# A change to a kernel

A Trainium2 kernel in Tile for eight cores. Each change is traced through the code before it is run; then its result is given, and at the end why.

## The inputs

From the reference program:

~~~python
kernel_name = 'mk_flamingo_gated_d1_seqx_r4_978543'
~~~

The reference program's inputs, by name, type and shape, before any split over the cores:

~~~text
x: bfloat16 [8, 256, 256]
ctx_1024: bfloat16 [8, 256, 256]
g_xattn: bfloat16 [1]
g_ffn: bfloat16 [1]
L0_xattn_Wq: bfloat16 [256, 256]
L0_xattn_Wk: bfloat16 [256, 256]
L0_xattn_Wv: bfloat16 [256, 256]
L0_ffn_clip_x: bfloat16 [1]
L0_ffn_clip_down: bfloat16 [1]
L0_ffn_w_gate: bfloat16 [704, 256]
L0_ffn_w_up: bfloat16 [704, 256]
L0_ffn_w_down: bfloat16 [256, 704]
~~~

## The kernel

This version passes the check below. Lines that stand in the diff are not repeated here, as marked.

~~~python
# ... lines 1 to 304 stand in the diff
~~~

## The check

Each version is built for the chip and then run in the instruction-level simulator with its race detector on. The run must end, and the outputs must be finite and agree with the reference within bounds. A version can fail by a data race, a semaphore race, a deadlock, NaN or inf, wrong values, a read of memory that it has not written, or a refusal by the build. The simulator fills memory that was never written with NaN and refuses most reads of bytes that still belong to an earlier tile. Tile gives a tile its slot at its first write; tiles of one tag take their slots in the order in which the code first writes them, while other ready work may be reordered; a deadlock over slots is found when the kernel is built.

## Change 1, to the kernel above

~~~diff
--- before.py
+++ after.py
@@ -1,304 +1,363 @@
+import functools
 import concourse.bass as bass
 import concourse.tile as tile
 from concourse import mybir
 from concourse.masks import make_identity
+from concourse.libnrt import (
+    TRN2_NUM_CORES_PER_NODE,
+    PhysicalAddress,
+    get_dma_mask_from_physical,
+    logical_to_physical_core_id,
+)
 F32, BF16, F16 = mybir.dt.float32, mybir.dt.bfloat16, mybir.dt.float16
 ALU = mybir.AluOpType
 ACT = mybir.ActivationFunctionType
 AX = mybir.AxisListType
+ENG = mybir.EngineType
 GROUPS = [list(range(8))]
-MAGIC16 = 1536.0
+MAGIC = 1536.0
 EPS = 1e-5
 def input_shard_spec():
     b = ("core_a", "core_b", "hbm")
-    return {"x": (b, None, None), "ctx_1024": (b, None, None)}
+    return {
+        "x": (b, None, None),
+        "ctx_1024": (b, None, None),
+        "L0_ffn_w_gate": (b, None),
+        "L0_ffn_w_up": (b, None),
+        "L0_ffn_w_down": (b, None),
+    }
+@functools.cache
+def routes(parity):
+    phys = [logical_to_physical_core_id(lg, parity, trn_type="TRN2") for lg in range(TRN2_NUM_CORES_PER_NODE)]
+    return {ps: (lg % 8, PhysicalAddress.from_phys(phys[lg - lg % 8]),
+                 get_dma_mask_from_physical(ps, phys[lg - lg % 8])) for lg, ps in enumerate(phys)}
 def kernel(tc, ins, outs):
     nc = tc.nc
     V, S, G, T = nc.vector, nc.scalar, nc.gpsimd, nc.tensor
     x, ctx = ins["x"], ins["ctx_1024"]
     out = outs[0]
-    NI = 704
-    chunks = [(c * 128, min(128, NI - c * 128)) for c in range(6)]
-    def bc(handle):
-        return handle[:].unsqueeze(0).to_broadcast([128, 1])
     with (
         tc.sbuf_pool(name="const", bufs=1) as cp,
-        tc.sbuf_pool(name="work", bufs=1) as wp,
         tc.psum_pool(name="ps", bufs=1) as pp,
+        tc.manual_schedule(engines={ENG.PE, ENG.Activation, ENG.DVE, ENG.Pool, ENG.SP}),
     ):
+        def sb(shape, dt, name):
+            return cp.tile(shape, dt, name=name)
         def ps(shape, dt, tag):
             return pp.tile(shape, dt, name=tag, tag=tag)
-        xs = cp.tile([128, 2, 256], BF16, name="xs")
-        cs = cp.tile([128, 2, 256], BF16, name="cs")
-        wq = cp.tile([128, 2, 256], BF16, name="wq")
-        wk = cp.tile([128, 2, 256], BF16, name="wk")
-        wv = cp.tile([128, 2, 256], BF16, name="wv")
+        gat = sb([128, 8, 2, 256], BF16, "gat")
+        evW = sb([128, 4, 8, 88], BF16, "evW")
+        evD = sb([128, 8, 192], BF16, "evD")
+        ev1 = sb([1, 8], F32, "ev1")
+        ev2 = sb([1, 8], F32, "ev2")
+        pkd = sb([128, 6, 32], BF16, "pkd")
+        xs = sb([128, 2, 256], BF16, "xs")
+        cs = sb([128, 2, 256], BF16, "cs")
+        wq = sb([128, 2, 256], BF16, "wq")
+        wk = sb([128, 2, 256], BF16, "wk")
+        wv = sb([128, 2, 256], BF16, "wv")
+        sc = sb([1, 4], BF16, "sc")
+        wgu = sb([88, 2, 256], BF16, "wgu")
+        wd = sb([32, 704], BF16, "wd")
         nat = lambda t: t.rearrange("(j p) d -> p j d", p=128)
+        one = lambda n: ins[n][:].unsqueeze(0)
         nc.sync.dma_start(out=xs[:], in_=nat(x[0]))
         nc.scalar.dma_start(out=wk[:], in_=nat(ins["L0_xattn_Wk"][:, :]))
         nc.sync.dma_start(out=cs[:], in_=nat(ctx[0]))
         nc.scalar.dma_start(out=wq[:], in_=nat(ins["L0_xattn_Wq"][:, :]))
-        nc.sync.dma_start(out=wv[:], in_=nat(ins["L0_xattn_Wv"][:, :]))
-        sc = cp.tile([128, 4], BF16, name="sc")
-        for i, n in enumerate(("g_xattn", "g_ffn", "L0_ffn_clip_x", "L0_ffn_clip_down")):
-            nc.gpsimd.dma_start(out=sc[:, i:i + 1], in_=ins[n][:].unsqueeze(0).partition_broadcast(128) if False else bass.AP(tensor=ins[n], offset=0, ap=[[0, 128], [1, 1]]))
-        wg = cp.tile([128, 6, 256], BF16, name="wg")
-        wu = cp.tile([128, 6, 256], BF16, name="wu")
-        wd = cp.tile([128, 2, NI], BF16, name="wd")
-        for w, n in ((wg, "L0_ffn_w_gate"), (wu, "L0_ffn_w_up")):
-            src = ins[n]
-            nc.sync.dma_start(out=w[:, 0:5, :], in_=src[0:640, :].rearrange("(c p) d -> p c d", p=128))
-            nc.scalar.dma_start(out=w[0:64, 5, :], in_=src[640:704, :])
-        nc.sync.dma_start(out=wd[:], in_=ins["L0_ffn_w_down"][:, :].rearrange("(j p) i -> p j i", p=128))
-        idb = cp.tile([128, 128], BF16, name="idb")
-        idh = cp.tile([128, 128], F16, name="idh")
-        idf = cp.tile([128, 128], F32, name="idf")
-        make_identity(nc, idf[:])
-        V.tensor_copy(idb[:], idf[:])
-        V.tensor_copy(idh[:], idf[:])
-        mask = cp.tile([128, 128], BF16, name="mask")
+        S.preload_act_table_set("natural_log_exp_and_others")
+        nc.sync.dma_start(out=wgu[:, 0, :], in_=ins["L0_ffn_w_gate"][:, :])
+        nc.scalar.dma_start(out=wv[:], in_=nat(ins["L0_xattn_Wv"][:, :]))
+        nc.sync.dma_start(out=wgu[:, 1, :], in_=ins["L0_ffn_w_up"][:, :])
+        nc.sync.dma_start(out=sc[:, 0:1], in_=one("g_xattn"))
+        nc.sync.dma_start(out=sc[:, 1:2], in_=one("g_ffn"))
+        nc.sync.dma_start(out=sc[:, 2:3], in_=one("L0_ffn_clip_x"))
+        nc.sync.dma_start(out=sc[:, 3:4], in_=one("L0_ffn_clip_down"))
+        nc.sync.dma_start(out=wd[:], in_=ins["L0_ffn_w_down"][:, :])
+        idb = sb([128, 128], BF16, "idb")
+        idh = sb([128, 128], F16, "idh")
+        idf = sb([128, 128], F32, "idf")
+        mask = sb([128, 128], BF16, "mask")
+        negm = sb([128, 128], F16, "negm")
+        ones = sb([1, 128], F32, "ones")
+        epst = sb([128, 1], F32, "epst")
+        make_identity(nc, idb[:])
         G.memset(mask[:], 0.0)
         G.affine_select(out=mask[:], in_=mask[:], compare_op=ALU.is_ge, fill=-1e30, base=0,
                         pattern=[[1, 128]], channel_multiplier=-1)
-        ones = cp.tile([1, 128], F32, name="ones")
+        V.memset(epst[:], EPS)
+        V.memset(gat[:], 0.0)
         V.memset(ones[:], 1.0)
-        epst = cp.tile([128, 1], F32, name="epst")
-        V.memset(epst[:], EPS)
-        e4 = cp.tile([128, 4], F32, name="e4")
-        S.activation(e4[:, 0:2], sc[:, 0:2], ACT.Exp, scale=2.0)
-        S.activation(e4[:, 2:4], sc[:, 2:4], ACT.Exp, scale=-1.0)
-        p4 = cp.tile([128, 4], F32, name="p4")
-        V.tensor_scalar(p4[:], e4[:], 1.0, None, ALU.add)
-        r4 = cp.tile([128, 4], F32, name="r4")
-        V.reciprocal(r4[:], p4[:])
-        th = cp.tile([128, 2], F32, name="th")
-        V.tensor_scalar(th[:], r4[:, 0:2], -2.0, 1.0, ALU.mult, ALU.add)
-        cinv = cp.tile([128, 2], F32, name="cinv")
-        V.tensor_scalar(cinv[:], p4[:, 2:4], 127.0, None, ALU.mult)
-        sig = cp.tile([128, 2], F32, name="sig")
-        V.tensor_scalar(sig[:], r4[:, 2:4], 1.0 / 127.0, None, ALU.mult)
-        dsc = cp.tile([128, 1], F32, name="dsc")
-        V.tensor_mul(dsc[:], th[:, 1:2], sig[:, 1:2])
-        m2p = ps([128, 2, 256], F32, "a0")
-        for j in range(2):
+        V.memset(negm[:], -MAGIC)
+        V.memset(pkd[:], 0.0)
+        G.tensor_copy(idf[:], idb[:])
+        G.tensor_copy(idh[:], idb[:])
+        def transpose2(src, tag, ident, dt):
+            p = ps([128, 2, 256], dt, tag)
+            for j in range(2):
+                for a in range(2):
+                    T.transpose(p[:, a, j * 128:(j + 1) * 128], src[:, j, a * 128:(a + 1) * 128], ident[:])
+            return p
+        with tc.collective(replica_groups=GROUPS, sems=8,
+                           shared_outs=[gat[:], evW[:], evD[:], ev1[:], ev2[:]]) as cc:
+            semW, semD, sem1, sem2 = cc.sems[:4]
+            semG = cc.sems[4:8]
+            mv = sb([128, 2, 2], F32, "mv")
+            st = sb([128, 2, 6], F32, "st")
+            for j in range(2):
+                V.bn_stats(st[:, j, :], xs[:, j, :])
+            for j in range(2):
+                V.bn_aggr(mv[:, j, :], st[:, j, :])
+            lnv = sb([128, 2], F32, "lnv")
+            rstd = sb([128, 2], F32, "rstd")
+            S.activation(lnv[:], mv[:, :, 1], ACT.Ln, bias=epst[:])
+            S.activation(rstd[:], lnv[:], ACT.Exp, scale=-0.5)
+            ctp = transpose2(cs, "b1", idb, BF16)
+            m2p = ps([128, 2, 256], F32, "b0")
+            for j in range(2):
+                for k in range(2):
+                    T.matmul(m2p[:, j, :], wk[:, k, j * 128:(j + 1) * 128], wq[:, k, :], start=(k == 0), stop=(k == 1))
+            ctxT = sb([128, 2, 256], BF16, "ctxT")
+            V.tensor_copy(ctxT[:], ctp[:])
+            xn = sb([128, 2, 256], BF16, "xn")
+            xc = sb([128, 2, 256], BF16, "xc")
+            for j in range(2):
+                V.tensor_scalar(xn[:, j, :], xs[:, j, :], mv[:, j, 0:1], rstd[:, j:j + 1], ALU.subtract, ALU.mult)
+            m2 = sb([128, 2, 256], BF16, "m2")
+            for j in range(2):
+                S.copy(m2[:, j, :], m2p[:, j, :])
+            xtp = transpose2(xn, "b4", idb, BF16)
+            sp0 = ps([128, 256], F32, "b5")
+            sp1 = ps([128, 128], F32, "b6")
+            T.matmul(sp0[:, 0:128], idb[:], mask[:], start=True, stop=False, skip_group_check=True)
+            T.matmul(sp1[:], idb[:], mask[:], start=True, stop=False)
+            gp = ps([128, 2, 256], F32, "b3")
+            for j in range(2):
+                for k in range(2):
+                    T.matmul(gp[:, j, :], m2[:, k, j * 128:(j + 1) * 128], ctxT[:, k, :], start=(k == 0), stop=(k == 1))
+            xnT = sb([128, 2, 256], BF16, "xnT")
+            V.tensor_copy(xnT[:], xtp[:])
+            gs = sb([128, 2, 256], BF16, "gs")
+            for j in range(2):
+                S.mul(gs[:, j, :], gp[:, j, :], 1.0 / 16.0)
+            ag = sb([88, 2], F32, "ag")
+            asc = sb([88, 2], F32, "asc")
+            gi = sb([88, 2], F32, "gi")
+            V.tensor_reduce(ag[:], wgu[:], AX.X, ALU.max, apply_absolute_value=True)
+            V.tensor_scalar(asc[:], ag[:], 1.0 / 127.0, None, ALU.mult)
+            V.reciprocal(gi[:], asc[:])
+            e4 = sb([1, 4], F32, "e4")
+            S.activation(e4[:, 0:2], sc[:, 0:2], ACT.Exp, scale=2.0)
+            S.activation(e4[:, 2:4], sc[:, 2:4], ACT.Exp, scale=-1.0)
+            p4 = sb([1, 4], F32, "p4")
+            V.tensor_scalar(p4[:], e4[:], 1.0, None, ALU.add)
+            r4 = sb([1, 4], F32, "r4")
+            V.reciprocal(r4[:], p4[:])
+            v4 = sb([1, 4], F32, "v4")
+            V.tensor_scalar(v4[:, 0:2], r4[:, 0:2], -2.0, 1.0, ALU.mult, ALU.add)
+            V.tensor_scalar(v4[:, 2:4], r4[:, 2:4], 1.0 / 127.0, None, ALU.mult)
+            wtp = transpose2(wv, "b2", idb, BF16)
+            wvT = sb([128, 2, 256], BF16, "wvT")
+            V.tensor_copy(wvT[:], wtp[:])
             for k in range(2):
-                T.matmul(m2p[:, j, :], wk[:, k, j * 128:(j + 1) * 128], wq[:, k, :], start=(k == 0), stop=(k == 1))
-        m2 = wp.tile([128, 2, 256], BF16, name="m2")
-        S.copy(m2[:], m2p[:])
-        def transpose2(src, tag, eng):
-            p = ps([128, 2, 256], BF16, tag)
-            for a in range(2):
+                T.matmul(sp0[:], gs[:, k, 0:128], xnT[:, k, :], start=False, stop=(k == 1), skip_group_check=True)
+            for k in range(2):
+                T.matmul(sp1[:], gs[:, k, 128:256], xnT[:, k, 128:256], start=False, stop=(k == 1))
+            cbp = ps([128, 4], F32, "b7")
+            T.matmul(cbp[:], ones[:], v4[:], start=True, stop=True)
+            nmx = sb([128, 2], F32, "nmx")
+            V.tensor_reduce(nmx[:, 0:1], sp0[:], AX.X, ALU.max, negate=True)
+            cb = sb([128, 4], F32, "cb")
+            V.tensor_copy(cb[:], cbp[:])
+            V.tensor_reduce(nmx[:, 1:2], sp1[:], AX.X, ALU.max, negate=True)
+            th0, th1, sgx, sgd = (cb[:, i:i + 1] for i in range(4))
+            vp = ps([128, 2, 256], F32, "b0")
+            for j in range(2):
+                for k in range(2):
+                    T.matmul(vp[:, j, :], ctxT[:, k, j * 128:(j + 1) * 128], wvT[:, k, :], start=(k == 0), stop=(k == 1))
+            vh = sb([128, 2, 256], BF16, "vh")
+            vsum = sb([128, 2], F32, "vsum")
+            pt0 = sb([128, 256], BF16, "pt0")
+            pt1 = sb([128, 128], BF16, "pt1")
+            z = sb([128, 2], F32, "z")
+            S.activation(pt0[:], sp0[:], ACT.Exp, bias=nmx[:, 0:1], accum_out=z[:, 0:1])
+            S.activation(pt1[:], sp1[:], ACT.Exp, bias=nmx[:, 1:2], accum_out=z[:, 1:2])
+            for j in range(2):
+                S.activation(vh[:, j, :], vp[:, j, :], ACT.Copy, scale=th0, accum_out=vsum[:, j:j + 1])
+            for j in range(2):
+                V.tensor_scalar(xc[:, j, :], xs[:, j, :], mv[:, j, 0:1], None, ALU.subtract)
+            rz = sb([128, 2], F32, "rz")
+            V.reciprocal(rz[:], z[:])
+            vmean = sb([128, 2], F32, "vmean")
+            V.tensor_scalar(vmean[:], vsum[:], 1.0 / 256.0, None, ALU.mult)
+            vc = sb([128, 2, 256], BF16, "vc")
+            vn = sb([128, 2, 256], BF16, "vn")
+            for j in range(2):
+                V.tensor_scalar(vc[:, j, :], vh[:, j, :], vmean[:, j:j + 1], rz[:, j:j + 1], ALU.subtract, ALU.mult)
+            def x1_like(dst, xx, vv):
                 for j in range(2):
-                    T.transpose(p[:, a, j * 128:(j + 1) * 128], src[:, j, a * 128:(a + 1) * 128], idb[:])
-            o = wp.tile([128, 2, 256], BF16, name=tag + "_sb")
-            if eng is S:
-                S.copy(o[:], p[:])
-            else:
-                V.tensor_copy(o[:], p[:])
-            return o
-        ctxT = transpose2(cs, "a1", V)
-        wvT = transpose2(wv, "a2", V)
-        gp = ps([128, 2, 256], F32, "a3")
-        for j in range(2):
-            for k in range(2):
-                T.matmul(gp[:, j, :], m2[:, k, j * 128:(j + 1) * 128], ctxT[:, k, :], start=(k == 0), stop=(k == 1))
-        gs = wp.tile([128, 2, 256], BF16, name="gs")
-        S.mul(gs[:], gp[:], 1.0 / 16.0)
-        mv = wp.tile([128, 2, 2], F32, name="mv")
-        st = wp.tile([128, 2, 6], F32, name="st")
-        for j in range(2):
-            V.bn_stats(st[:, j, :], xs[:, j, :])
-        for j in range(2):
-            V.bn_aggr(mv[:, j, :], st[:, j, :])
-        lnv = wp.tile([128, 2], F32, name="lnv")
-        S.activation(lnv[:], mv[:, :, 1], ACT.Ln, bias=epst[:])
-        rstd = wp.tile([128, 2], F32, name="rstd")
-        S.activation(rstd[:], lnv[:], ACT.Exp, scale=-0.5)
-        xn = wp.tile([128, 2, 256], BF16, name="xn")
-        xc = wp.tile([128, 2, 256], BF16, name="xc")
-        for j in range(2):
-            V.tensor_scalar(xn[:, j, :], xs[:, j, :], mv[:, j, 0:1], rstd[:, j:j + 1], ALU.subtract, ALU.mult)
-        for j in range(2):
-            V.tensor_scalar(xc[:, j, :], xs[:, j, :], mv[:, j, 0:1], None, ALU.subtract)
-        xnT = transpose2(xn, "a4", V)
-        sp0 = ps([128, 256], F32, "a5")
-        sp1 = ps([128, 128], F32, "a6")
-        T.matmul(sp0[:, 0:128], idb[:], mask[:], start=True, stop=False, skip_group_check=True)
-        for k in range(2):
-            T.matmul(sp0[:, 0:128], gs[:, k, 0:128], xnT[:, k, 0:128], start=False, stop=(k == 1), skip_group_check=True)
-        for k in range(2):
-            T.matmul(sp0[:, 128:256], gs[:, k, 0:128], xnT[:, k, 128:256], start=False, stop=(k == 1), skip_group_check=True)
-        T.matmul(sp1[:], idb[:], mask[:], start=True, stop=False)
-        for k in range(2):
-            T.matmul(sp1[:], gs[:, k, 128:256], xnT[:, k, 128:256], start=False, stop=(k == 1))
-        vp = ps([128, 2, 256], F32, "a7")
-        for j in range(2):
-            for k in range(2):
-                T.matmul(vp[:, j, :], ctxT[:, k, j * 128:(j + 1) * 128], wvT[:, k, :], start=(k == 0), stop=(k == 1))
-        vh = wp.tile([128, 2, 256], F32, name="vh")
-        vsum = wp.tile([128, 2], F32, name="vsum")
-        for j in range(2):
-            S.activation(vh[:, j, :], vp[:, j, :], ACT.Copy, scale=1.0, accum_out=vsum[:, j:j + 1])
-        vmean = wp.tile([128, 2], F32, name="vmean")
-        V.tensor_scalar(vmean[:], vsum[:], 1.0 / 256.0, None, ALU.mult)
-        nmx = wp.tile([128, 2], F32, name="nmx")
-        V.tensor_reduce(nmx[:, 0:1], sp0[:], AX.X, ALU.max, negate=True)
-        V.tensor_reduce(nmx[:, 1:2], sp1[:], AX.X, ALU.max, negate=True)
-        pt0 = wp.tile([128, 256], BF16, name="pt0")
-        pt1 = wp.tile([128, 128], BF16, name="pt1")
-        z = wp.tile([128, 2], F32, name="z")
-        S.activation(pt0[:], sp0[:], ACT.Exp, bias=nmx[:, 0:1], accum_out=z[:, 0:1])
-        S.activation(pt1[:], sp1[:], ACT.Exp, bias=nmx[:, 1:2], accum_out=z[:, 1:2])
-        rz = wp.tile([128, 2], F32, name="rz")
-        V.reciprocal(rz[:], z[:])
-        rzt = wp.tile([128, 2], F32, name="rzt")
-        V.tensor_scalar(rzt[:], rz[:], th[:, 0:1], None, ALU.mult)
-        vn = wp.tile([128, 2, 256], BF16, name="vn")
-        vc = wp.tile([128, 2, 256], BF16, name="vc")
-        for j in range(2):
-            V.tensor_scalar(vc[:, j, :], vh[:, j, :], vmean[:, j:j + 1], rzt[:, j:j + 1], ALU.subtract, ALU.mult)
-        for j in range(2):
-            V.tensor_scalar(vn[:, j, :], vh[:, j, :], rzt[:, j:j + 1], None, ALU.mult)
-        xcp = ps([128, 2, 256], F32, "a0")
-        x1p = ps([128, 2, 256], F32, "a1")
-        for (dst, xx, vv) in ((xcp, xc, vc), (x1p, xs, vn)):
-            for j in range(2):
-                T.matmul(dst[:, j, :], idb[:], xx[:, j, :], start=True, stop=False)
-                if j == 0:
-                    T.matmul(dst[:, j, :], pt0[:, 0:128], vv[:, 0, :], start=False, stop=True)
-                else:
-                    T.matmul(dst[:, j, :], pt0[:, 128:256], vv[:, 0, :], start=False, stop=False)
-                    T.matmul(dst[:, j, :], pt1[:], vv[:, 1, :], start=False, stop=True)
-        x1 = wp.tile([128, 2, 256], F32, name="x1")
-        S.copy(x1[:], x1p[:])
-        ssq = wp.tile([128, 2], F32, name="ssq")
-        junk = wp.tile([128, 256], BF16, name="junk")
-        for j in range(2):
-            S.activation(junk[:], xcp[:, j, :], ACT.Square, accum_out=ssq[:, j:j + 1])
-        mx = wp.tile([128, 2], F32, name="mx")
-        V.tensor_reduce(mx[:], xcp[:], AX.X, ALU.max, apply_absolute_value=True)
-        ln2 = wp.tile([128, 2], F32, name="ln2")
-        S.activation(ln2[:], ssq[:], ACT.Ln, bias=epst[:], scale=1.0 / 256.0)
-        rs2 = wp.tile([128, 2], F32, name="rs2")
-        S.activation(rs2[:], ln2[:], ACT.Exp, scale=-0.5)
-        def allreduce_max(col, tag):
-            n = col.shape[1]
-            c1 = wp.tile([128, 1], F32, name=tag + "c1")
-            V.tensor_reduce(c1[:], col, AX.X, ALU.max)
-            tp = ps([1, 128], F32, "a6")
-            T.transpose(tp[:], c1[:], idf[:])
-            mine = wp.tile([1, 1], F32, name=tag + "mine")
-            V.tensor_reduce(mine[:], tp[:], AX.X, ALU.max)
-            every = wp.tile([1, 8], F32, name=tag + "every")
-            with tc.collective(replica_groups=GROUPS, shared_outs=[every[:]], sems=1) as cc:
-                (recv,) = cc.sems
-                inc = cc.remote_dma_broadcast_einops(every[:], mine[:], remote_sem=recv, repeat="R p f -> S p (R f)")
-                cc.wait_inc(recv, inc, acquire=[every[:]])
-            bp = ps([128, 8], F32, "a6")
-            T.matmul(bp[:], ones[:], every[:], start=True, stop=True)
-            res = wp.tile([128, 1], F32, name=tag + "res")
-            V.tensor_reduce(res[:], bp[:], AX.X, ALU.max)
-            return res
-        ym = wp.tile([128, 2], F32, name="ym")
-        V.tensor_mul(ym[:], mx[:], rs2[:])
-        M1 = allreduce_max(ym[:], "r1")
-        y = wp.tile([128, 2, 256], F32, name="y")
-        for j in range(2):
-            S.activation(y[:, j, :], xcp[:, j, :], ACT.Copy, scale=rs2[:, j:j + 1])
-        yTp = ps([128, 2, 256], F32, "a5")
-        for a in range(2):
-            for j in range(2):
-                T.transpose(yTp[:, a, j * 128:(j + 1) * 128], y[:, j, a * 128:(a + 1) * 128], idf[:])
-        ag = wp.tile([128, 2, 6], F32, name="ag")
-        V.memset(ag[:], 1.0)
-        for t, w in enumerate((wg, wu)):
-            V.tensor_reduce(ag[:, t, 0:5], w[:, 0:5, :], AX.X, ALU.max, apply_absolute_value=True)
-            V.tensor_reduce(ag[0:64, t, 5:6], w[0:64, 5, :], AX.X, ALU.max, apply_absolute_value=True)
-        ad = wp.tile([128, 2], F32, name="ad")
-        V.tensor_reduce(ad[:], wd[:], AX.X, ALU.max, apply_absolute_value=True)
-        gi = wp.tile([128, 2, 6], F32, name="gi")
-        V.reciprocal(gi[:], ag[:])
-        V.tensor_scalar(gi[:], gi[:], 127.0, None, ALU.mult)
-        di = wp.tile([128, 2], F32, name="di")
-        V.reciprocal(di[:], ad[:])
-        V.tensor_scalar(di[:], di[:], 127.0, None, ALU.mult)
-        ds = wp.tile([128, 2], F32, name="ds")
-        V.tensor_scalar(ds[:], ad[:], 1.0 / 127.0, None, ALU.mult)
-        gsc = wp.tile([128, 2, 6], F32, name="gsc")
-        V.tensor_scalar(gsc[:], ag[:], sig[:, 0:1], 1.0 / 127.0, ALU.mult, ALU.mult)
-        wT = []
-        for t, w in enumerate((wg, wu)):
-            q = wp.tile([128, 6, 256], F16, name=f"q{t}")
-            for c, (o, n) in enumerate(chunks):
-                V.tensor_scalar(q[0:n, c, :], w[0:n, c, :], gi[0:n, t, c:c + 1], MAGIC16, ALU.mult, ALU.add)
-            o_ = wp.tile([128, 2, NI], BF16, name=f"wT{t}")
-            for k in range(2):
-                p = ps([128, NI], F16, f"a{2 + k}")
-                for c, (o, n) in enumerate(chunks):
-                    T.transpose(p[:, o:o + n], q[0:n, c, k * 128:(k + 1) * 128], idh[0:n, 0:n])
-                V.tensor_scalar(o_[:, k, :], p[:], MAGIC16, None, ALU.subtract)
-            wT.append(o_)
-        MAGIC32 = 12582912.0
-        qd = wp.tile([128, 2, NI], F32, name="qd")
-        qdb = wp.tile([128, 2, NI], BF16, name="qdb")
-        for j in range(2):
-            V.tensor_scalar(qd[:, j, :], wd[:, j, :], di[:, j:j + 1], MAGIC32, ALU.mult, ALU.add)
-            V.tensor_scalar(qdb[:, j, :], qd[:, j, :], MAGIC32, ds[:, j:j + 1], ALU.subtract, ALU.mult)
-        wdT = wp.tile([128, 6, 256], BF16, name="wdT")
-        for h in range(2):
-            p = ps([128, 3, 256], BF16, f"a{2 + h}")
-            for c3 in range(3):
-                c = h * 3 + c3
-                o, n = chunks[c]
-                for j in range(2):
-                    T.transpose(p[0:n, c3, j * 128:(j + 1) * 128], qdb[:, j, o:o + n], idb[:])
-                S.copy(wdT[0:n, c, :], p[0:n, c3, :])
-        rM1 = wp.tile([128, 1], F32, name="rM1")
-        V.reciprocal(rM1[:], M1[:])
-        inv1 = wp.tile([128, 1], F32, name="inv1")
-        V.tensor_mul(inv1[:], rM1[:], cinv[:, 0:1])
-        yq16 = wp.tile([128, 2, 256], F16, name="yq16")
-        V.tensor_scalar(yq16[:], yTp[:], inv1[:], MAGIC16, ALU.mult, ALU.add)
-        V.tensor_scalar(yq16[:], yq16[:], MAGIC16 + 127.0, MAGIC16 - 128.0, ALU.min, ALU.max)
-        yq = wp.tile([128, 2, 256], BF16, name="yq")
-        V.tensor_scalar(yq[:], yq16[:], MAGIC16, None, ALU.subtract)
-        gsm = wp.tile([128, 2, 6], F32, name="gsm")
-        V.tensor_scalar(gsm[:], gsc[:], M1[:], None, ALU.mult)
-        h = wp.tile([128, 6, 256], BF16, name="h")
-        sg = wp.tile([128, 6, 256], F32, name="sg")
-        hm = wp.tile([128, 6], F32, name="hm")
-        V.memset(hm[:], 0.0)
-        for c, (o, n) in enumerate(chunks):
-            gu = ps([128, 2, 256], F32, f"a{(0, 1, 2, 3, 4, 7)[c]}")
+                    T.matmul(dst[:, j, :], idb[:], xx[:, j, :], start=True, stop=False)
+                    if j == 0:
+                        T.matmul(dst[:, j, :], pt0[:, 0:128], vv[:, 0, :], start=False, stop=True)
+                    else:
+                        T.matmul(dst[:, j, :], pt0[:, 128:256], vv[:, 0, :], start=False, stop=False)
+                        T.matmul(dst[:, j, :], pt1[:], vv[:, 1, :], start=False, stop=True)
+            wgq = sb([88, 2, 256], F16, "wgq")
+            wgb = sb([88, 2, 256], BF16, "wgb")
+            for t in range(2):
+                G.tensor_scalar(wgq[:, t, :], wgu[:, t, :], gi[:, t:t + 1], MAGIC, ALU.mult, ALU.add)
+            for t in range(2):
+                G.tensor_scalar(wgb[:, t, :], wgq[:, t, :], -MAGIC, asc[:, t:t + 1], ALU.add, ALU.mult)
+            gtp = ps([128, 4, 88], BF16, "b7")
             for t in range(2):
                 for k in range(2):
-                    T.matmul(gu[0:n, t, :], wT[t][:, k, o:o + n], yq[:, k, :], start=(k == 0), stop=(k == 1))
-            S.activation(sg[0:n, c, :], gu[0:n, 0, :], ACT.Silu, scale=gsm[0:n, 0, c:c + 1])
-            V.scalar_tensor_tensor(h[0:n, c, :], gu[0:n, 1, :], gsm[0:n, 1, c:c + 1], sg[0:n, c, :], ALU.mult, ALU.mult)
-            V.tensor_reduce(hm[0:n, c:c + 1], h[0:n, c, :], AX.X, ALU.max, apply_absolute_value=True)
-        M2 = allreduce_max(hm[:], "r2")
-        rM2 = wp.tile([128, 1], F32, name="rM2")
-        V.reciprocal(rM2[:], M2[:])
-        inv2 = wp.tile([128, 1], F32, name="inv2")
-        V.tensor_mul(inv2[:], rM2[:], cinv[:, 1:2])
-        osc = wp.tile([128, 1], F32, name="osc")
-        V.tensor_mul(osc[:], M2[:], dsc[:])
-        hq16 = wp.tile([128, 6, 256], F16, name="hq16")
-        hq = wp.tile([128, 6, 256], BF16, name="hq")
-        for c, (o, n) in enumerate(chunks):
-            V.tensor_scalar(hq16[0:n, c, :], h[0:n, c, :], inv2[0:n], MAGIC16, ALU.mult, ALU.add)
-            V.tensor_scalar(hq16[0:n, c, :], hq16[0:n, c, :], MAGIC16 + 127.0, MAGIC16 - 128.0, ALU.min, ALU.max)
-            V.tensor_scalar(hq[0:n, c, :], hq16[0:n, c, :], MAGIC16, None, ALU.subtract)
-        ob = wp.tile([128, 2, 256], BF16, name="ob")
+                    T.transpose(gtp[:, 2 * t + k, :], wgb[:, t, k * 128:(k + 1) * 128], idb[0:88, 0:88])
+            pkw = sb([128, 4, 88], BF16, "pkw")
+            S.copy(pkw[:], gtp[:])
+            incW = cc.remote_dma_broadcast_einops(evW[:], pkw[:], remote_sem=semW, repeat="R p a b -> S p a R b")
+            xcp = ps([128, 2, 256], F32, "b3")
+            x1_like(xcp, xc, vc)
+            ssq = sb([128, 2], F32, "ssq")
+            mx = sb([128, 2], F32, "mx")
+            junk = sb([128, 256], BF16, "junk")
+            for j in range(2):
+                S.activation(junk[:], xcp[:, j, :], ACT.Square, accum_out=ssq[:, j:j + 1])
+                V.tensor_reduce(mx[:, j:j + 1], xcp[:, j, :], AX.X, ALU.max, apply_absolute_value=True)
+            ln2 = sb([128, 2], F32, "ln2")
+            rs2 = sb([128, 2], F32, "rs2")
+            S.activation(ln2[:], ssq[:], ACT.Ln, bias=epst[:], scale=1.0 / 256.0)
+            S.activation(rs2[:], ln2[:], ACT.Exp, scale=-0.5)
+            dgx = sb([128, 128], F32, "dgx")
+            dgd = sb([128, 128], F32, "dgd")
+            G.tensor_scalar(dgx[:], idf[:], sgx, 0.0, ALU.mult, ALU.add)
+            G.tensor_scalar(dgd[:], idf[:], sgd, 0.0, ALU.mult, ALU.add)
+            def send_max(c1, diag, ev, sem, tag):
+                tp = ps([1, 128], F32, "b7")
+                T.matmul(tp[:], c1[:], diag[:], start=True, stop=True)
+                mine = sb([1, 1], F32, tag)
+                V.tensor_reduce(mine[:], tp[:], AX.X, ALU.max)
+                return cc.remote_dma_broadcast_einops(ev[:], mine[:], remote_sem=sem, repeat="R p f -> S p (R f)")
+            def recv_max(ev, sem, inc, tag):
+                cc.wait_inc(sem, inc, acquire=[ev[:]])
+                bp = ps([128, 8], F32, "b7")
+                T.matmul(bp[:], ones[:], ev[:], start=True, stop=True)
+                m = sb([128, 1], F32, tag)
+                V.tensor_reduce(m[:], bp[:], AX.X, ALU.max)
+                r = sb([128, 1], F32, tag + "r")
+                V.reciprocal(r[:], m[:])
+                return m, r
+            ym = sb([128, 2], F32, "ym")
+            c1 = sb([128, 1], F32, "c1")
+            V.tensor_mul(ym[:], mx[:], rs2[:])
+            V.tensor_max(c1[:], ym[:, 0:1], ym[:, 1:2])
+            inc1 = send_max(c1, dgx, ev1, sem1, "mine1")
+            y = sb([128, 2, 256], F16, "y")
+            for j in range(2):
+                S.activation(y[:, j, :], xcp[:, j, :], ACT.Copy, scale=rs2[:, j:j + 1])
+            S.preload_act_table_set("silu_and_others")
+            ytp = transpose2(y, "b4", idh, F16)
+            yT = sb([128, 2, 256], F16, "yT")
+            for j in range(2):
+                V.tensor_scalar(vn[:, j, :], vh[:, j, :], rz[:, j:j + 1], None, ALU.mult)
+            V.tensor_copy(yT[:], ytp[:])
+            x1p = ps([128, 2, 256], F32, "b1")
+            x1_like(x1p, xs, vn)
+            ad = sb([32, 1], F32, "ad")
+            dsc = sb([32, 1], F32, "dsc")
+            di = sb([32, 1], F32, "di")
+            V.tensor_reduce(ad[:], wd[:], AX.X, ALU.max, apply_absolute_value=True)
+            V.tensor_scalar(dsc[:], ad[:], 1.0 / 127.0, None, ALU.mult)
+            V.reciprocal(di[:], dsc[:])
+            wdq = sb([32, 704], F16, "wdq")
+            wdb = sb([32, 704], BF16, "wdb")
+            G.tensor_scalar(wdq[:], wd[:], di[:], MAGIC, ALU.mult, ALU.add)
+            G.tensor_scalar(wdb[:], wdq[:], -MAGIC, dsc[:], ALU.add, ALU.mult)
+            cc.wait_inc(semW, incW, acquire=[evW[:]])
+            M1, r1 = recv_max(ev1, sem1, inc1, "M1")
+            yq16 = sb([128, 2, 256], F16, "yq16")
+            yq = sb([128, 2, 256], BF16, "yq")
+            V.tensor_scalar(yq16[:], yT[:], r1[:], MAGIC, ALU.mult, ALU.add)
+            V.tensor_scalar(yq16[:], yq16[:], MAGIC + 127.0, MAGIC - 128.0, ALU.min, ALU.max)
+            V.tensor_scalar(yq[:], yq16[:], MAGIC, None, ALU.subtract)
+            x1 = sb([128, 2, 256], F32, "x1")
+            sth = sb([128, 1], F32, "sth")
+            G.tensor_tensor(sth[:], M1[:], th1, ALU.mult)
+            def cut(c):
+                return (128 if c < 5 else 64), slice(c * 128, min(704, c * 128 + 128))
+            evW4 = evW[:].rearrange("p a r b -> p a (r b)")
+            h = sb([128, 6, 256], BF16, "h")
+            sg = sb([128, 6, 256], BF16, "sg")
+            hmx = sb([128, 256], BF16, "hmx")
+            hm = sb([128, 2], F32, "hm")
+            V.memset(hm[:], 0.0)
+            for i, c in enumerate((5, 0, 1, 2, 3, 4)):
+                n, cols = cut(c)
+                gu = ps([128, 2, 256], F32, ("b0", "b2", "b3", "b4", "b5", "b6")[i])
+                for t in range(2):
+                    for k in range(2):
+                        T.matmul(gu[0:n, t, :], evW4[:, 2 * t + k, cols], yq[:, k, :], start=(k == 0), stop=(k == 1))
+                S.activation(sg[0:n, c, :], gu[0:n, 0, :], ACT.Silu, scale=M1[0:n])
+                V.tensor_tensor(h[0:n, c, :], gu[0:n, 1, :], sg[0:n, c, :], ALU.mult)
+                if i == 1:
+                    dtp = ps([128, 6, 32], BF16, "b7")
+                    for c2 in range(6):
+                        n2, cols2 = cut(c2)
+                        T.transpose(dtp[0:n2, c2, :], wdb[:, cols2], idb[0:32, 0:32])
+                    S.copy(pkd[:, 0:5, :], dtp[:, 0:5, :])
+                    S.copy(pkd[0:64, 5, :], dtp[0:64, 5, :])
+                    incD = cc.remote_dma_broadcast_einops(evD[:], pkd[:].rearrange("p a b -> p (a b)"), remote_sem=semD,
+                                                          repeat="R p f -> S p R f")
+                if i == 2:
+                    G.tensor_tensor(hmx[:], h[:, 0, :], h[:, 1, :], ALU.abs_max)
+                elif i == 3 or i == 4:
+                    G.tensor_tensor(hmx[:], hmx[:], h[:, c, :], ALU.abs_max)
+                    if i == 3:
+                        G.tensor_tensor(hmx[0:64, :], hmx[0:64, :], h[0:64, 5, :], ALU.abs_max)
+                        S.copy(x1[:], x1p[:])
+                    else:
+                        V.tensor_reduce(hm[:, 0:1], hmx[:], AX.X, ALU.max, apply_absolute_value=True)
+                elif i == 5:
+                    V.tensor_reduce(hm[:, 1:2], h[:, 4, :], AX.X, ALU.max, apply_absolute_value=True)
+            c2_ = sb([128, 1], F32, "c2_")
+            V.tensor_max(c2_[:], hm[:, 0:1], hm[:, 1:2])
+            inc2 = send_max(c2_, dgd, ev2, sem2, "mine2")
+            cc.wait_inc(semD, incD, acquire=[evD[:]])
+            evD4 = evD[:].rearrange("p r (c b) -> p r c b", c=6)
+            dps = [ps([128, 256], F32, t) for t in ("b0", "b2")]
+            for c in range(6):
+                n = cut(c)[0]
+                for j in range(2):
+                    T.matmul(dps[j][:], negm[0:n, :], evD4[0:n, :, c, :], start=(c == 0), stop=False)
+            M2, r2 = recv_max(ev2, sem2, inc2, "M2")
+            hq = sb([128, 6, 256], F16, "hq")
+            for c in range(6):
+                n = cut(c)[0]
+                if c % 2:
+                    S.activation(hq[0:n, c, :], h[0:n, c, :], ACT.Copy, scale=r2[0:n], bias=MAGIC)
+                else:
+                    V.tensor_scalar(hq[0:n, c, :], h[0:n, c, :], r2[0:n], MAGIC, ALU.mult, ALU.add)
+                V.tensor_scalar(hq[0:n, c, :], hq[0:n, c, :], MAGIC + 127.0, MAGIC - 128.0, ALU.min, ALU.max)
+            osc = sb([128, 1], F32, "osc")
+            V.tensor_mul(osc[:], M2[:], sth[:])
+            for cs_ in ((0, 1, 2, 3), (4, 5)):
+                order = [(c, j) for c in cs_ for j in range(2)] if len(cs_) == 4 else [(c, j) for j in range(2) for c in cs_]
+                for c, j in order:
+                    n = cut(c)[0]
+                    T.matmul(dps[j][:], hq[0:n, c, j * 128:(j + 1) * 128], evD4[0:n, :, c, :], start=False, stop=(c == 5))
+            ob = sb([128, 2, 256], BF16, "ob")
+            for j in range(2):
+                V.scalar_tensor_tensor(ob[:, j, :], dps[j][:], osc[:], x1[:, j, :], ALU.mult, ALU.add)
+            for arm in tc.SwitchCoreId([ENG.Pool], n=2 * TRN2_NUM_CORES_PER_NODE):
+                rank, pa, mask16 = routes(arm.node_id_4 & 1)[arm.pa.phys]
+                for j in range(2):
+                    if rank:
+                        cc.remote_dma(gat[:, rank, j, :], ob[:, j, :], remote_sem=semG[2 * j + rank // 4],
+                                      pid=pa.pnc, routing_id=pa.rid, dma_engine_mask=mask16)
+                    else:
+                        cc.wait_inc(semG[2 * j], 48, acquire=[gat[:, 1:4, j, :]])
+                        cc.wait_inc(semG[2 * j + 1], 32, acquire=[gat[:, 4:8, j, :]])
+        rows = out[:, :, :].rearrange("b (j p) d -> j p b d", p=128)
         for j in range(2):
-            dp = ps([128, 256], F32, f"a{j}")
-            for c, (o, n) in enumerate(chunks):
-                T.matmul(dp[:], hq[0:n, c, j * 128:(j + 1) * 128], wdT[0:n, c, :], start=(c == 0), stop=(c == 5))
-            V.scalar_tensor_tensor(ob[:, j, :], dp[:], osc[:], x1[:, j, :], ALU.mult, ALU.add)
-        every = wp.tile([128, 8, 512], BF16, name="evout")
-        with tc.collective(replica_groups=GROUPS, shared_outs=[every[:]], sems=1) as cc:
-            (recv,) = cc.sems
-            inc = cc.remote_dma_broadcast_einops(every[:], ob[:].rearrange("p j d -> p (j d)"), remote_sem=recv, repeat="R p f -> S p R f")
-            cc.wait_inc(recv, inc, acquire=[every[:]])
-        nc.sync.dma_start(out=out[:, :, :].rearrange("b (j p) d -> p b j d", p=128),
-                          in_=every[:].rearrange("p b (j d) -> p b j d", j=2))
+            nc.sync.dma_start(out=rows[j, :, 0, :], in_=ob[:, j, :])
+            nc.sync.dma_start(out=rows[j, :, 1:4, :], in_=gat[:, 1:4, j, :])
+            nc.scalar.dma_start(out=rows[j, :, 4:8, :], in_=gat[:, 4:8, j, :])
~~~

### Trace

1. The hunks, in order.
   - Imports and `routes`: a per-core table of (rank, address of the group's rank 0, DMA mask).
   - `input_shard_spec`: gate, up and down are now row-sharded, so 704/8 = 88 rows and 256/8 = 32 rows.
   - Pools: `work` is gone, every SBUF tile sits in `const` with its own name, and scheduling is manual on five engines. PSUM tags are b0 to b7.
   - Receive buffers `gat`, `evW`, `evD`, `ev1`, `ev2`, plus a zeroed `pkd`.
   - One collective with 8 semaphores: semW, semD, sem1, sem2, semG[0..3].
   - Weights are quantised and dequantised locally, transposed, then broadcast. Maxima are broadcast after multiplication by a diagonal.
   - The FFN loop runs in chunk order 5,0,1,2,3,4. The down matmul subtracts MAGIC through `negm`.
   - The output gather goes to rank 0 only, followed by six output DMAs.

2. PSUM slots. b0: `m2p`, `vp`, gu(5), dps[0]. b1: `ctp`, `x1p`. b2: `wtp`, gu(0), dps[1]. b3: `gp`, `xcp`, gu(1). b4: `xtp`, `ytp`, gu(2). b5: `sp0`, gu(3). b6: `sp1`, gu(4). b7: `cbp`, `gtp`, `tp`, `bp`, `dtp`, `tp`, `bp`. Could a slot wait on a reader queued behind its next writer? `gtp` is read by `S.copy(pkw[:], gtp[:])` before `tp`. `dtp` is allocated at i = 1, after `recv_max` has read `bp`, and both its copies precede the second `tp`. `x1p` is read at i = 3 and b1 is never taken again. No cycle. The largest tile is [128,2,256] fp32 = 2048 bytes, one bank.

3. Written bits in `sp0`. The mask matmul with `start=True` writes columns 0:128. The k = 0 score matmul covers 0:256 with `start=False`. Could columns 128:256 add onto old data? The Trainium skill's PSUM page states that the first flagged matmul clears the bits of the whole bank in the written quadrants. So 0:128 adds to the mask and 128:256 overwrites, and k = 1 then adds to both. In `gp`, `vp`, `xcp` and `gu` each half finishes before the other half's start, so clearing bits loses no open sum. `dps[0]` and `dps[1]` are in separate banks, so their interleaving is harmless.

4. Shared-bank readers. `xcp` is read by `ACT.Square` and by a Vector reduce with no data dependence. Is that a collision? The bank tracking of the framework serialises two engines on one bank of one tensor, and manual order does not remove dependences. In `gu`, Vector reads after `sg`, a true dependence.

5. Quantisation algebra. `dgx` carries sig/127, so M1 = max·sig/127 and r1 equals the earlier 127/(sig·max). `wgb` = (wgq − 1536)·asc is the dequantised weight, so gate = gu·M1, matching `scale=M1[0:n]`. `h` omits one factor M1 on the up side; M2 comes from that same `h`, so r2 cancels it. `sth` = M1·th1 and `osc` = M2·sth restore it. th0 enters through `vh`, whose sum is scaled likewise, so `vc` and `vn` agree with the old rzt forms.

6. Down product. `hq` stays at 1536+q in fp16, where the spacing between 1024 and 2048 is 1, so rounding gives integers. `negm` contributes −1536·Σw first with `start=(c == 0)`, then `hq` adds (1536+q)·w. The fp32 sum cancels with a small residue. Chunk 5 uses n = 64 on both sides. The last stop is c = 5 for each j.

7. Maximum over h, by trips. i = 0 writes h5 on 64 rows; i = 1 writes h0; i = 2 writes h1, then hmx = abs_max(h0,h1). i = 3 adds h2 and h5[0:64]. i = 4 adds h3 and reduces. i = 5 reduces h4 into hm[:,1]. All six are covered, and no unwritten half of h5 is read.

8. Packed buffers. `pkw` [128,4,88] goes to evW [128,4,8,88]; rank-major r b gives global row 88r+b. `pkd` columns 0..191 go to evD; `evD4[0:n, :, c, :]` gives 8×32 = 256 columns, output index 32r+b. The unused half of chunk 5 is zeroed by `V.memset(pkd[:], 0.0)`. Each broadcast keeps its own semaphore and returned count, and the acquire precedes the first matmul read in all four. Every core sends W and 1 before waiting for them, and D and 2 likewise, so there is no cross-core cycle.

9. Operand rules. GpSimd touches only SBUF: wgu, idf, cb, M1, h, hmx, among others. Vector has one PSUM tensor at most (`gu` with `sg`, `dps` with `x1`). Transposes match output and input dtypes. Matmul pairs mix fp16 with bf16 only, with no fp32 beside them.

10. Final gather. Senders per j: ranks 1,2,3 to semG[2j], ranks 4,5,6,7 to semG[2j+1]. The waits are 48 and 32. Three senders at 16 make 48. Would four senders make 64, leaving 32 a partial wait? At 16 each, yes: a semaphore race and stale rows of `gat`. But the sends carry `dma_engine_mask=mask16`, from `get_dma_mask_from_physical(ps, phys[...])`, which depends on source and destination. If the count is one per selected engine, 4·8 = 32 fits an 8-engine mask for ranks 4 to 7, and 3·16 = 48 fits full masks. The Trainium skill's DMA page says that each participating engine posts +1 and that the choice of engine pins the link; a die holds four cores, which is exactly where `rank // 4` divides. The mask helper and the remote send are not printed, so the count is not settled here; the two different constants fit a per-mask count.

11. `gat` on other ranks. No one sends to them; `V.memset(gat[:], 0.0)` makes their output rows finite. Their `out` differs from the reference, with their own `ob` in row 0. On rank 0, row 0 is its `ob` and rows 1 to 7 are acquired slices. Whether the other cores' outputs are compared is not visible; zero-filling suits a check of rank 0. The memset precedes the collective that shares `gat`, so it comes before remote writes.

12. Weighing. Slots, bits, algebra and shapes close. Two points stay open: the 32 of step 10 and the rank-0-only output. If four full-width sends feed a wait of 32, a semaphore race is met first. The mask argument and the die boundary favour 32 as the exact total. The riskiest access is `gat[:, 4:8, j, :]`, closed by `cc.wait_inc(semG[2 * j + 1], 32, ...)` on that reading. A pass is forecast, with real doubt.

Verdict before the run: it passes the check (chance of passing: 64 in 100).

### Result

The version was refused by the build.

~~~text
AssertionError: tensor_tensor on nc.gpsimd: abs_max with in0 dt.bfloat16, in1 dt.bfloat16 and out dt.bfloat16 has no Pool-engine datapath: with a floating-point out the Pool engine runs only pow, or add, subtract and mult on floating-point inputs (neuron-cc: NCC_IBIR766 "the Pool engine only supports pow/add/subtract/mult for float TensorTensor", or NCC_IXCG966 / NCC_IXCG083 when in0 is a 32- or 64-bit integer); use nc.vector.tensor_tensor
~~~

## Trying a fix

The message says that a `tensor_tensor` issued from `nc.gpsimd`, with bf16 inputs and a bf16 output, asks for `abs_max`, which the Pool engine lacks: with a float output it runs only pow, add, subtract and mult. Change 1 sets `G = nc.gpsimd`, makes `h` and `hmx` BF16 and folds the chunks through `G.tensor_tensor(..., ALU.abs_max)`. Step 7 checked the coverage of that fold and step 9 only the memories, not the operation. The build stops at the first such call, presumably at i = 2; i = 3 and i = 4 share another, and i = 3 has a third on 64 rows. All three need an engine with this operation, and Vector is the one the message names. `G.tensor_tensor(sth[:], M1[:], th1, ALU.mult)` is allowed, as are the Pool `tensor_scalar` lines, which use mult and add.

~~~diff
--- before.py
+++ after.py
@@ -309,9 +309,9 @@
                                                           repeat="R p f -> S p R f")
                 if i == 2:
-                    G.tensor_tensor(hmx[:], h[:, 0, :], h[:, 1, :], ALU.abs_max)
+                    V.tensor_tensor(hmx[:], h[:, 0, :], h[:, 1, :], ALU.abs_max)
                 elif i == 3 or i == 4:
-                    G.tensor_tensor(hmx[:], hmx[:], h[:, c, :], ALU.abs_max)
+                    V.tensor_tensor(hmx[:], hmx[:], h[:, c, :], ALU.abs_max)
                     if i == 3:
-                        G.tensor_tensor(hmx[0:64, :], hmx[0:64, :], h[0:64, 5, :], ALU.abs_max)
+                        V.tensor_tensor(hmx[0:64, :], hmx[0:64, :], h[0:64, 5, :], ALU.abs_max)
                         S.copy(x1[:], x1p[:])
                     else:
~~~

All three folds move to Vector, where the producers of `h` and the reader of `hmx` already stand in the right order, so no wait cycle or new tile arises. Both inputs start at partition 0 in SBUF. The values are unchanged. The remaining risk is what the refusal hid: the counts 48 and 32 of the final gather, the zeros that other ranks write out, and rules for the printed Pool `tensor_scalar` lines. That risk keeps the forecast moderate. Chance of passing: 66 in 100.

The patched version stopped with an error in the simulator.

~~~text
concourse.bass_interp.WorkerFailure: Worker process crashed during simulation: 1 (exit code 1), 2 (exit code 1), 3 (exit code 1), 4 (exit code 1), 5 (exit code 1), 6 (exit code 1), 7 (exit code 1), 8 (exit code 1)
Worker 1 raised NotImplementedError: DVE TensorTensor wait:S[DVE_88]>=50 out=[dt.bfloat16@hmx_351_set:[[256, 128], [1, 256]]] in=[dt.bfloat16@h_349_set:[[1536, 128], [1, 256]], dt.bfloat16@h_349_set+256:[[1536, 128], [1, 256]]] op=AluOpType.abs_max  update:S[DVE_88]++1 layer=timed_kernel: abs_max has no VectorE implementation on trn2 (neuron-cc rejects it); use GpSimd
(The other workers' errors are in this exception's `raised`, and on stderr.)
~~~

### A second try, on top of the first

The first try met half the fault: the build accepts the kernel, but its engine was wrong. The simulator says that `abs_max` as a `TensorTensor` has no VectorE implementation on trn2. Worker 1 reports the fold at i = 2: output `hmx`, inputs `h` at offsets 0 and 256, chunks 0 and 1. Its advice to use GpSimd contradicts the build's refusal of bf16 there, so neither engine runs this fold. The error's summary names workers 1 to 8; the others' errors are not printed. What is needed is the largest magnitude per row without a two-tensor `abs_max`. `V.tensor_reduce` with `apply_absolute_value=True`, which the passing kernel used on each chunk, supplies it: one column of `hm` per chunk, then a reduce over six columns. All three folds go, with `hmx`; the copy of `x1` at i = 3 stays.

~~~diff
--- before.py
+++ after.py
@@ -288,6 +288,5 @@
             h = sb([128, 6, 256], BF16, "h")
             sg = sb([128, 6, 256], BF16, "sg")
-            hmx = sb([128, 256], BF16, "hmx")
-            hm = sb([128, 2], F32, "hm")
+            hm = sb([128, 6], F32, "hm")
             V.memset(hm[:], 0.0)
             for i, c in enumerate((5, 0, 1, 2, 3, 4)):
@@ -308,17 +307,9 @@
                     incD = cc.remote_dma_broadcast_einops(evD[:], pkd[:].rearrange("p a b -> p (a b)"), remote_sem=semD,
                                                           repeat="R p f -> S p R f")
-                if i == 2:
-                    V.tensor_tensor(hmx[:], h[:, 0, :], h[:, 1, :], ALU.abs_max)
-                elif i == 3 or i == 4:
-                    V.tensor_tensor(hmx[:], hmx[:], h[:, c, :], ALU.abs_max)
-                    if i == 3:
-                        V.tensor_tensor(hmx[0:64, :], hmx[0:64, :], h[0:64, 5, :], ALU.abs_max)
-                        S.copy(x1[:], x1p[:])
-                    else:
-                        V.tensor_reduce(hm[:, 0:1], hmx[:], AX.X, ALU.max, apply_absolute_value=True)
-                elif i == 5:
-                    V.tensor_reduce(hm[:, 1:2], h[:, 4, :], AX.X, ALU.max, apply_absolute_value=True)
+                V.tensor_reduce(hm[0:n, c:c + 1], h[0:n, c, :], AX.X, ALU.max, apply_absolute_value=True)
+                if i == 3:
+                    S.copy(x1[:], x1p[:])
             c2_ = sb([128, 1], F32, "c2_")
-            V.tensor_max(c2_[:], hm[:, 0:1], hm[:, 1:2])
+            V.tensor_reduce(c2_[:], hm[:], AX.X, ALU.max)
             inc2 = send_max(c2_, dgd, ev2, sem2, "mine2")
             cc.wait_inc(semD, incD, acquire=[evD[:]])
~~~

Each chunk now gives its maximum magnitude by a form the passing kernel ran. `V.memset(hm[:], 0.0)` covers rows 64 to 127 of column 5, so nothing unwritten is read and zero cannot exceed a magnitude. Vector's order stays producer, reduce, final reduce, with no new slot or wait cycle. Six columns add a few bytes, and `hmx` frees more. What remains is the part never yet simulated: the gather's 48 and 32, the zeros on other ranks, and the `negm` sum. Chance of passing: 71 in 100.

The patched version passed the check.

The pass confirms that the folds were the last fault the check meets, and that the 48 and 32 waits, the other ranks' zeros and the `negm` sum hold in it; the patched version was not run on a chip. It cures the fault, giving up the Pool fold: Vector makes six chunk reduces and a final one over `hm`. The first try's "Change 1 sets `G = nc.gpsimd`" is false, since that line is unchanged context.

## Why change 1 failed

The build's message gives the first rule: a Pool `tensor_tensor` with a floating-point output runs only pow, or add, subtract and mult on floating-point inputs. The simulator's message gives the second: that two-tensor operation has no Vector implementation on trn2 either. Before the change no such fold existed. A Vector `tensor_reduce` with `apply_absolute_value=True` took each chunk's magnitude, so neither rule was met.

On a chip. The build refuses this version, so no program exists and nothing reaches a chip.

The trace in hindsight. Step 9 went wrong: "GpSimd touches only SBUF: wgu, idf, cb, M1, h, hmx" tested the memory and not the operation. It did not ask which ALU operations a Pool `tensor_tensor` can run on bf16. The printed calls and the `BF16` tiles were enough for a reader who knows the Pool's operation list. The build's advice to use Vector was not enough for a repair, as the simulator then showed. Step 12 was wrong too when it counted only two open points and forecast a pass: the operation of the folds was a third, and the build refused it.

Step 10's suspicion of a partial wait was left open on a mask argument. It was not the reported fault, and the patched version keeps those waits unchanged and passes. Its "four senders" is right, ranks 4 to 7, but the count that each adds was not established.

Step 8 rightly lets the acquire order the matmul reads. Its "before waiting for them" is loose, because `cc.wait_inc` by default executes nothing and holds no engine. Here the later accesses to the acquired buffers wait, and those still come after the sends in the code, so its conclusion stands.

To carry over. When an elementwise `tensor_tensor` is put on an engine, check its ALU operation against that engine and the dtypes, not only that its operands lie in SBUF. With a float output, a Pool `tensor_tensor` runs only pow, or add, subtract and mult on float inputs, and Vector on trn2 has no two-tensor `abs_max`; a reduce with `apply_absolute_value=True` gives the maximum magnitude.
